# A change to a kernel

A Trainium2 kernel in raw Bass. Each change is traced through the code before it is run; then its result is given, and at the end why.

## The inputs

From the reference program:

~~~python
kernel_name = 'mk_adj_preln_d4_adj_256_01d9a2'
~~~

The reference program's inputs, by name, type and shape:

~~~text
x: float32 [4096, 256]
adj: int32 [4096, 4096]
L0_gnn_W: float32 [256, 256]
L0_gnn_a_src: float32 [256, 1]
L0_gnn_a_dst: float32 [256, 1]
L0_gnn_W_bcdt: float32 [256, 384]
L0_gnn_b_bcdt: float32 [384]
L0_gnn_abp_w: float32 [128, 256]
L0_gnn_abp_b: float32 [256]
L0_gnn_cp_w: float32 [128, 1]
L0_gnn_cp_b: float32 [1]
L0_gnn_W_hz: float32 [256, 1024]
L0_gnn_b_hz: float32 [1024]
L0_gnn_out_w: float32 [512, 256]
L0_gnn_out_b: float32 [256]
L0_gnn_fe1_w: float32 [256, 512]
L0_gnn_fe1_b: float32 [512]
L0_gnn_fe_ln_g: float32 [512]
L0_gnn_fe_ln_b: float32 [512]
L0_gnn_fe2_w: float32 [512, 256]
L0_gnn_fe2_b: float32 [256]
L0_gnn_A: float32 [128]
L0_gnn_D: float32 [1]
L0_gnn_g1_w: float32 [512, 512]
L0_gnn_g1_b: float32 [512]
L0_gnn_g_ln_g: float32 [512]
L0_gnn_g_ln_b: float32 [512]
L0_gnn_g2_w: float32 [512, 256]
L0_gnn_g2_b: float32 [256]
L0_gnn_ln_g: float32 [256]
L0_gnn_ln_b: float32 [256]
L1_gnn_W: float32 [256, 256]
L1_gnn_b: float32 [256]
L2_gnn_W: float32 [256, 256]
L2_gnn_a: float32 [512, 1]
L3_gnn_Wq: float32 [256, 256]
L3_gnn_Wk: float32 [256, 256]
L3_gnn_Wv: float32 [256, 256]
~~~

## The kernel

This version passes the check below. Parts that the changes do not touch are left out, as marked.

~~~python
import math
from contextlib import ExitStack
import concourse.bass as bass
from concourse import mybir
F32 = mybir.dt.float32
F16 = mybir.dt.float16
BF16 = mybir.dt.bfloat16
U8 = mybir.dt.uint8
I32 = mybir.dt.int32
ALU = mybir.AluOpType
ACT = mybir.ActivationFunctionType
AX_X = mybir.AxisListType.X
ds = bass.ds
P = 128
N = 4096
D = 256
T = N // P
R = 4
G = T // R
GW = R * P
K = D // P
S = 128
# ... lines 23 to 31 left out
class Steps:
    def __init__(self, sem):
        self.sem, self.base = sem, START
    def plan(self, *stages):
        self.first, self.per, self.made = {}, 0, 0
        for name, n in stages:
            self.first[name] = self.per
            self.per += n
    def at(self, rnd, stage, i=0):
        return self.base + rnd * self.per + (self.first[stage] + i + 1)
    def before(self, rnd, stage, i=0, back=1):
        assert self.base >= back * self.per
        return self.at(rnd - back, stage, i)
    def one(self, stage, i=0):
        assert self.first[stage] + i == self.made % self.per, (stage, i, self.made % self.per)
        self.made += 1
        return 1
# ... lines 49 to 53 left out
        self.sem = sem
    def upto(self, i):
        return i + 1
# ... lines 57 to 63 left out
        at = 0
# ... lines 65 to 68 left out
    bias, at = {}, 0
# ... lines 70 to 73 left out
def build(nc, a, out):
# ... lines 75 to 82 left out
    def sb(stack, name, shape, dt):
        n = sum(x.split(".")[0] == name for x in named)
        named.add(f"{name}.{n}")
        return stack.enter_context(nc.sbuf_tensor(f"{name}_{n}" if n else name, shape, dt))
    def sem(name):
        return top.enter_context(nc.semaphore(name))
    with top:
        psum = top.enter_context(nc.psum_tensor("bank", [P, 8, 512], F32))
        bank = [psum[:, i, :] for i in range(8)]
        pe_s, act_s, dve_s, pool_s = (Steps(sem(n)) for n in ("pe_done", "act_done", "dve_done", "pool_done"))
# ... lines 93 to 122 left out
        def w(name, k, c0=0, c1=None):
            pack, at, _, n = where[name]
            at += k * n
            c1 = n if c1 is None else c1
            return packs[pack][0][:, at + c0:at + c1], packs[pack][1][:, at + c0:at + c1]
# ... lines 128 to 141 left out
        def cols(t, k, r):
            return t[0][:, k, r * P:(r + 1) * P], t[1][:, k, r * P:(r + 1) * P]
# ... lines 144 to 152 left out
        def four_rows(t):
            return t[:, 0:R * D].rearrange("p (r n) -> p r n", r=R)
# ... lines 155 to 195 left out
        def opening():
            NB = bias_n // P
            with ExitStack() as mem, nc.Block() as block:
# ... lines 199 to 201 left out
                xg = sb(mem, "x_all", [P, G, R * D], F32)
                h = [sb(mem, f"h_{i}", [P, R * D], F32) for i in range(2)]
                hT = [[sb(mem, f"hT_{i}_{p}", [P, K, GW], F16) for p in ("hi", "lo")] for i in range(2)]
# ... lines 205 to 208 left out
                nb = sb(mem, "nb", [P, G * R], F32)
# ... lines 210 to 263 left out
                pieces = 4
# ... lines 265 to 319 left out
                def _(act):
                    def make_h(g):
# ... lines 322 to 324 left out
                        for r in range(R):
                            n = g * R + r
                            last = nc.scalar.activation(h[g % 2][:, r * D:(r + 1) * D], xg[:, g, r * D:(r + 1) * D],
                                                        ACT.Relu, bias=nb[:, n:n + 1], scale=rstd[:, n:n + 1])
                        last.then_inc(h_made.sem, 1)
                    def make_hT_hi(g):
                        act.wait_ge(hT_made.sem, hT_made.upto(g))
                        if g >= 2:
                            act.wait_ge(wh_made.sem, wh_made.upto((g - 2) * R + R - 1))
                        nc.scalar.copy(hT[g % 2][0][:, :, :], psum[:, 2 * (g % 2):2 * (g % 2) + 2, :]
                                       ).then_inc(hT_hi.sem, 1)
                    def keep_wh(g):
                        act.wait_ge(wh_made.sem, wh_made.upto(g * R + R - 1))
                        nc.scalar.copy(wh[:, g * R * D:(g + 1) * R * D].rearrange("p (r n) -> p r n", r=R),
                                       psum[:, 4:8, 0:D]).then_inc(wh_kept.sem, 1)
                    load(act, first32[:, :, 0:D], a["L0_gnn_W"].rearrange("(k p) n -> p k n", p=P), s_first)
                    load(act, vecs[:, 0:D], a["L0_gnn_a_src"].partition_broadcast(P), s_first)
                    load(act, vecs[:, D:2 * D], a["L0_gnn_a_dst"].partition_broadcast(P), s_first)
                    make_h(0)
                    act.wait_ge(cfolded.sem, cfolded.upto(1))
                    act.wait_ge(folded.sem, folded.upto(2 * K - 1))
                    nc.scalar.copy(first[0][:, :], first32[:, :, :].rearrange("p k n -> p (k n)")).then_inc(first_hi.sem, 1)
                    make_hT_hi(0)
                    make_h(1)
                    for g in range(G):
# ... lines 350 to 354 left out
                        if 3 <= g < 3 + pieces:
                            if g == 3:
                                act.wait_ge(s_w, 16 * len(dense_in))
                            nc.scalar.copy(piece(w_dense[0], g - 3), piece(dense32, g - 3)).then_inc(weights_hi.sem, 1)
                @block.vector
                def _(dve):
                    def moments(g):
                        dve.wait_ge(*x_here(g))
                        for r in range(g * R, (g + 1) * R):
                            last = nc.vector.bn_stats(st[:, r, :], xg[:, g, (r % R) * D:(r % R + 1) * D])
# ... lines 365 to 370 left out
                        nc.vector.tensor_scalar(ve[:, g * R:(g + 1) * R], mv[:, g * R:(g + 1) * R, 1], EPS, None, ALU.add
                                                ).then_inc(moment.sem, 1)
                    def shift_row(g):
                        c = slice(g * R, (g + 1) * R)
                        dve.wait_ge(rooted.sem, rooted.upto(g))
                        nc.vector.scalar_tensor_tensor(out=nb[:, c], in0=mv[:, c, 0], scalar=-1.0, in1=rstd[:, c],
                                                       op0=ALU.mult, op1=ALU.mult).then_inc(shifted.sem, 1)
                    def make_hT_lo(g):
                        dve.wait_ge(hT_hi.sem, hT_hi.upto(g))
# ... lines 380 to 386 stand in the diff
                        dve.wait_ge(weights_hi.sem, weights_hi.upto(i))
                        nc.vector.tensor_tensor(piece(w_dense[1], i), piece(dense32, i), piece(w_dense[0], i),
                                                ALU.subtract).then_inc(weights_lo.sem, 1)
                    def cut_bias():
                        dve.wait_ge(s_bias, 16 * (2 + len(bias_rows)))
                        nc.vector.tensor_tensor_reduce(
                            out=junk[:, 8, 0:S], in0=bc[:, :], in1=cpw[:, :], scale=1.0, scalar=1.0, op0=ALU.mult,
                            op1=ALU.add, accum_out=kc[:, 1:2]).then_inc(summed_c.sem, 1)
                        nc.vector.tensor_tensor(brow[:, :], brow[:, :], arow[:, :], ALU.add).then_inc(bias_cut.sem, 1)
                        for i in range(3):
                            dve.wait_ge(bias_cut.sem, bias_cut.upto(2 * i))
                            nc.vector.tensor_copy(part[i][:, :], brow[:, :]).then_inc(bias_cut.sem, 1)
                            if i < 2:
                                dve.wait_ge(bias_cut.sem, bias_cut.upto(2 * i + 1))
                                nc.vector.tensor_tensor(brow[:, :], brow[:, :], part[i][:, :], ALU.subtract
                                                        ).then_inc(bias_cut.sem, 1)
                        dve.wait_ge(summed_c.sem, summed_c.upto(0))
                        nc.vector.tensor_tensor(kc[:, 0:1], kc[:, 0:1], kc[:, 1:2], ALU.add).then_inc(summed_c.sem, 1)
# ... lines 405 to 407 left out
                    for k in range(K):
                        last = nc.vector.tensor_tensor_reduce(
                            out=junk[:, 4 + k, 0:S], in0=wc[:, k, :], in1=cpw[:, :], scale=1.0, scalar=0.0,
                            op0=ALU.mult, op1=ALU.add, accum_out=vcol[:, k:k + 1])
                        last.then_inc(vfolded.sem, 1)
                    n = 0
                    for k in range(K):
                        for j in range(2):
                            nc.vector.tensor_tensor_reduce(
                                out=junk[:, n, :], in0=first32[:, k, 0:D], in1=vecs[:, (1 - j) * D:(2 - j) * D],
                                scale=1.0, scalar=0.0, op0=ALU.mult, op1=ALU.add,
# ... lines 419 to 421 left out
                    for k in range(K):
                        nc.vector.tensor_tensor_reduce(
                            out=junk[:, 6 + k, :], in0=first32[:, k, 0:D], in1=bank[7][:, 0:D], scale=1.0, scalar=0.0,
                            op0=ALU.mult, op1=ALU.add, accum_out=first32[:, k, D + 2:D + 3]).then_inc(cfolded.sem, 1)
                    moments(1)
                    dve.wait_ge(first_hi.sem, first_hi.upto(0))
                    nc.vector.tensor_tensor(first[1][:, :], first32[:, :, :].rearrange("p k n -> p (k n)"), first[0][:, :],
                                            ALU.subtract).then_inc(first_lo.sem, 1)
# ... lines 430 to 432 left out
                    for g in range(G):
                        if g == 0:
                            moments(3)
                        if g + 2 < G:
                            shift_row(g + 2)
                        if g + 1 < G:
# ... lines 439 to 451 stand in the diff
                        pe.wait_ge(h_made.sem, h_made.upto(g))
                        if g >= 2:
                            pe.wait_ge(hT_lo.sem, hT_lo.upto(g - 2))
# ... lines 455 to 457 left out
                                                           h[g % 2][:, r * D + k * P:r * D + (k + 1) * P], ident[:, :])
                        last.then_inc(hT_made.sem, 1)
                    def make_wh(g):
# ... lines 461 to 466 stand in the diff
                                     [((hT[g % 2][0][:, k, c], hT[g % 2][1][:, k, c]), w0(k)) for k in range(K)]
                                     ).then_inc(wh_made.sem, 1)
                    pe.wait_ge(made.sem, made.upto(0))
                    pe.wait_ge(vfolded.sem, vfolded.upto(K - 1))
                    for k in range(K):
                        last = nc.tensor.matmul(bank[7][:, k * P:(k + 1) * P], vcol[:, k:k + 1].broadcast_to([P, P]),
# ... lines 473 to 479 left out
                        if g + 2 < G:
                            make_hT(g + 2)
        def first_layer():
# ... lines 483 to 488 stand in the diff
            QW = R * GW
            SL = 0.2
            V = value(VA)
            with ExitStack() as mem, nc.Block() as block:
# ... lines 493 to 509 left out
                TH = sb(mem, "th", [P, R * D], F32)
                xg = sb(mem, "xg2", [P, R * D], F32)
                ag = sb(mem, "ag", [P, R * D], F32)
                rden = sb(mem, "rden", [P, R], F32)
# ... lines 514 to 572 left out
                gate32 = [flat(t) if i == 2 else t[:, :] for i, t in enumerate((TH, ag, gy))]
                def gate_piece(part, i):
                    return w_gate[part][:, i * 2 * H:(i + 1) * 2 * H]
# ... lines 576 to 581 left out
                def _(sp):
# ... lines 583 to 592 left out
                    def load_later():
# ... lines 594 to 597 left out
                        sp.dma_start(vecs[:, :], a["L2_gnn_a"].partition_broadcast(P)).then_inc(s_later, 16)
# ... lines 599 to 676 left out
                def _(act):
# ... lines 678 to 682 left out
                    def value_high(t):
                        nc.scalar.mul(v_row(V, 0, t, D), wh[:, t * D:(t + 1) * D], vprime[:, t:t + 1]).then_inc(v_hi.sem, 1)
# ... lines 685 to 767 left out
                    def keep_fe2(d, j):
# ... lines 769 to 772 left out
                        nc.scalar.copy(half(wr, j), bank[b][:, :]).then_inc(fe2_kept.sem, 1)
                    def scale_rows(f):
# ... lines 775 to 777 left out
                        else:
                            act.wait_ge(gate_lo.sem, gate_lo.upto(2))
# ... lines 780 to 782 left out
                        for r in range(R):
                            nc.scalar.mul(row(ag, r), bank[r][:, 0:D], rden[:, r:r + 1]).then_inc(scaled.sem, 1)
                    def cT_high(f, j):
                        act.wait_ge(cT_made.sem, cT_made.upto(2 * f + j))
                        act.wait_ge(out_made.sem, out_made.upto(f))
                        nc.scalar.copy(cT[0][:, K * j:K * (j + 1), :], pair(AB)).then_inc(cT_hi.sem, 1)
# ... lines 789 to 806 left out
                    def sT_high(f, j):
# ... lines 808 to 810 left out
                        nc.scalar.copy(flat(sT[0][:, :, :]), TH[:, :]).then_inc(sT_hi.sem, 1)
# ... lines 812 to 825 left out
                    def V_high(z):
# ... lines 827 to 829 left out
                        nc.scalar.copy(own_rows(z, 0)[:, :, 0:D], four_rows(ag)).then_inc(V_hi.sem, 1)
# ... lines 831 to 838 left out
                    def last_cT_high(j):
# ... lines 840 to 842 left out
                        nc.scalar.copy(cT[0][:, k:k + K, :], pair((CD, AB)[j])).then_inc(cT_hi.sem, 1)
# ... lines 844 to 863 left out
                    def last_sT_high(j):
# ... lines 865 to 869 left out
                        nc.scalar.copy(flat(last_sT[j][0][:, :, :]), last_silu[j]).then_inc(sT_hi.sem, 1)
# ... lines 871 to 877 left out
                    nc.scalar.activation(omega[:, :], dtil[:, :], ACT.Exp, scale=1.0 - SL).then_inc(omega_x.sem, 1)
                    act.wait_ge(lifted.sem, lifted.upto(0))
                    nc.scalar.activation(gam[:, :], gam[:, :], ACT.Exp, scale=SL - 1.0).then_inc(gam_x.sem, 1)
# ... lines 881 to 898 stand in the diff
                            if hq == 1 and i >= 1:
                                hp_z(d - 1, 2)
                                mT_high(d - 1, 1)
# ... lines 902 to 986 left out
                def _(dve):
# ... lines 988 to 1006 left out
                    def value_low(t):
                        dve.wait_ge(v_hi.sem, v_hi.upto(t))
                        nc.vector.scalar_tensor_tensor(out=v_row(V, 1, t, D), in0=wh[:, t * D:(t + 1) * D],
                                                       scalar=vprime[:, t:t + 1], in1=v_row(V, 0, t, D), op0=ALU.mult,
                                                       op1=ALU.subtract).then_inc(v_lo.sem, 1)
# ... lines 1012 to 1099 left out
                    def add_hs(d):
                        dve.wait_ge(hs_made.sem, hs_made.upto(d))
                        dve.wait_ge(fe2_kept.sem, fe2_kept.upto(2 * d + 1))
                        nc.vector.tensor_tensor(wr[:, :], wr[:, :], hsr[:, :], ALU.add).then_inc(w_made.sem, 1)
# ... lines 1104 to 1143 left out
                    def cT_low(f, j):
                        dve.wait_ge(cT_hi.sem, cT_hi.upto(2 * f + j))
                        dve.wait_ge(out_made.sem, out_made.upto(f))
                        nc.vector.tensor_tensor(cT[1][:, K * j:K * (j + 1), :], pair(AB), cT[0][:, K * j:K * (j + 1), :],
                                                ALU.subtract).then_inc(cT_lo.sem, 1)
# ... lines 1149 to 1165 left out
                    def asmbT_low(d):
                        dve.wait_ge(aT_hi.sem, aT_hi.upto(d))
                        nc.vector.tensor_tensor(asmbT[1], bank[AB][:, :], asmbT[0], ALU.subtract).then_inc(aT_lo.sem, 1)
# ... lines 1169 to 1182 left out
                    def make_dl(f):
# ... lines 1184 to 1186 left out
                        nc.vector.tensor_tensor(hsr[:, :], ag[:, :], hsr[:, :], ALU.subtract).then_inc(dl_made.sem, 1)
                    def sT_low(f, j):
# ... lines 1189 to 1191 left out
                        nc.vector.tensor_tensor(flat(sT[1][:, :, :]), TH[:, :], flat(sT[0][:, :, :]), ALU.subtract
                                                ).then_inc(sT_lo.sem, 1)
                    def feT_low(d, j):
# ... lines 1195 to 1197 left out
                        nc.vector.tensor_tensor(flat(feT[1][:, :, :]), F[:, :], flat(feT[0][:, :, :]), ALU.subtract
                                                ).then_inc(feT_lo.sem, 1)
                    nc.vector.tensor_reduce(red[:, :], sdc[:, :, 0], AX_X, ALU.max).then_inc(reded.sem, 1)
                    nc.vector.tensor_scalar(c1[:, :], sdc[:, :, 2], kc[:, 0:1], None, ALU.add).then_inc(c1_made.sem, 1)
# ... lines 1202 to 1204 left out
                    nc.vector.tensor_scalar(dtil[:, :], sdc[:, :, 0], dmax[:, 0:1], None, ALU.subtract
                                            ).then_inc(dtiled.sem, 1)
                    nc.vector.tensor_scalar(gam[:, :], sdc[:, :, 1], dmax[:, 0:1], 0.0, ALU.add, ALU.max
# ... lines 1208 to 1211 left out
                    nc.vector.tensor_scalar(omega[:, :], omega[:, :], PSCALE, None, ALU.mult).then_inc(omega_s.sem, 1)
                    dve.wait_ge(v_col.sem, v_col.upto(0))
                    nc.vector.tensor_tensor(v_column(VA, 1), vprime[:, :], v_column(VA, 0), ALU.subtract).then_inc(v_col.sem, 1)
# ... lines 1215 to 1220 stand in the diff
                            u = i * T + 2 * hq
                            weigh(u)
                            weigh(u + 1)
                            if hq == 6 and i >= 1:
                                cT_low(f, 1)
                            if u >= 2:
# ... lines 1227 to 1238 stand in the diff
                            if hq == 0:
                                if i >= 2:
                                    sT_low(z, 1)
# ... lines 1242 to 1625 left out
        def moments(dve, g, srcs, st, mv, ve, names, ready_all=None):
# ... lines 1627 to 1633 left out
            dve.wait_ge(dve_s.sem, dve_s.at(g, names[0], R - 1))
            dve.sem_inc(s_pass[0], 1)
            for r in range(R):
                nc.vector.bn_aggr(mv[:, r, :], st[:, r, :]).then_inc(dve_s.sem, dve_s.one(names[1], r))
            dve.wait_ge(dve_s.sem, dve_s.at(g, names[1], R - 1))
            nc.vector.tensor_scalar(ve[:, :], mv[:, :, 1], EPS, None, ALU.add
                                    ).then_inc(dve_s.sem, dve_s.one(names[2]))
        def inverse_root(pool, g, rstd, ve, var, stage):
            pool.wait_ge(dve_s.sem, dve_s.at(g, var))
            nc.gpsimd.tensor_tensor(rstd[:, :], ve[:, :], nhalf[:, 0:R], ALU.pow
                                    ).then_inc(pool_s.sem, pool_s.one(stage))
        def shift(dve, g, nb, mv, rstd, stage, rstage):
            dve.wait_ge(pool_s.sem, pool_s.at(g, rstage))
            nc.vector.scalar_tensor_tensor(out=nb[:, :], in0=mv[:, :, 0], scalar=-1.0, in1=rstd[:, :],
                                           op0=ALU.mult, op1=ALU.mult).then_inc(dve_s.sem, dve_s.one(stage))
# ... lines 1649 to 1667 left out
        def aggregate(V, side, slope=None, wh=None, then=None):
            weighted = slope is not None
            v_at = v_row if weighted else v_own
            with ExitStack() as mem, nc.Block() as block:
# ... lines 1672 to 1680 left out
                rden = sb(mem, "rden", [P, R], F32)
# ... lines 1682 to 1693 left out
                work = side(mem, ag)
# ... lines 1695 to 1729 left out
                def _(sp):
                    def quad(g, q):
# ... lines 1732 to 1736 left out
                        sp.dma_start(mask[:, q % MS, :], mask_d[ds(g * P, P), q * (R * GW):(q + 1) * (R * GW)]
# ... lines 1738 to 1740 left out
                    groups(sp, quad, work["sync"], None, None, work.get("sync_beside"))
                    if "sync" in then:
                        then["sync"](sp)
                @block.gpsimd
                def _(pool):
# ... lines 1746 to 1751 stand in the diff
                    if "pool" in then:
                        then["pool"](pool)
                @block.scalar
                def _(act):
                    def quad(g, q):
                        if not weighted:
                            act.wait_ge(*mask_here(g, q))
                        for r in range(R):
# ... lines 1760 to 1762 left out
                            nc.scalar.copy(ph[:, slot(q, r), :], p32[:, r, :] if weighted else
                                           mask[:, q % MS, r * GW:(r + 1) * GW]
                                           ).then_inc(act_q.sem, act_q.one("hi", r))
                    def gam_row(q):
                        act.wait_ge(gam_spread.sem, gam_spread.upto(q))
                        nc.scalar.copy(s_row[:, q * GW:(q + 1) * GW], bank[4 + q % R][:, :]).then_inc(gam_rowed.sem, 1)
                    def make(q):
# ... lines 1770 to 1775 left out
                        nc.scalar.copy(four_values(V, 0, q), four_rows(wh[:, q * R * D:(q + 1) * R * D])
                                       ).then_inc(v_hi.sem, 1)
                    def part(act, g, q):
                        if q == late:
                            work["sums_free"](act, g)
                            for r in range(R):
                                act.wait_ge(dve_s.sem, dve_s.at(g, "rden", r))
                                nc.scalar.mul(row(ag, r), bank[r][:, 0:D], rden[:, r:r + 1]
                                              ).then_inc(act_s.sem, act_s.one("ag", r))
                        work["act"](act, g, q)
                    if weighted:
# ... lines 1787 to 1793 left out
                        nc.scalar.copy(v_column(V, 0), vprime[:, :]).then_inc(v_col.sem, 1)
                        gam_row(0)
                    groups(act, quad, part, make if weighted else None, work.get("act_between"), (then or work).get("act_beside"))
# ... lines 1797 to 1799 left out
                def _(dve):
                    def quad(g, q):
# ... lines 1802 to 1807 left out
                        for r in range(R):
                            dve.wait_ge(dve_q.sem, dve_q.before(n, "lo", r))
                            nc.vector.scalar_tensor_tensor(
# ... lines 1811 to 1813 left out
                                ).then_inc(dve_q.sem, dve_q.one("p32", r))
                        if not isinstance(g, int):
                            middle(g - 1, q)
                        for r in range(R):
# ... lines 1818 to 1820 left out
                            nc.vector.tensor_tensor(pl[:, slot(q, r), :], p32[:, r, :], ph[:, slot(q, r), :],
                                                    ALU.subtract).then_inc(dve_q.sem, dve_q.one("lo", r))
                        if isinstance(g, int):
                            dve.wait_ge(v_hi.sem, v_hi.upto(q))
                            nc.vector.tensor_tensor(
                                four_values(V, 1, q), four_rows(wh[:, q * R * D:(q + 1) * R * D]), four_values(V, 0, q),
                                ALU.subtract).then_inc(v_lo.sem, 1)
                    def inverse(g, i0, i1):
                        for i in range(i0, i1):
# ... lines 1830 to 1835 left out
                            nc.vector.reciprocal(rden[:, i:i + 1], bank[i][:, D:D + 1]
                                                 ).then_inc(dve_s.sem, dve_s.one("rden", i))
# ... lines 1838 to 1871 left out
                def _(pe):
# ... lines 1873 to 1893 left out
                    def quad_by_rows(g, q):
                        for r in range(R):
                            made(g, q, r)
                        for i in range(R):
                            if q == 0:
                                pe.wait_ge(act_s.sem, act_s.before(g, "ag", i))
                            for r in range(R):
                                last = tile_row(q, r, i)
                                if i == R - 1:
                                    last.then_inc(pe_q.sem, pe_q.one("pv", r))
                            if q == Q - 1 and i < R - 1:
                                last.then_inc(pe_r.sem, pe_r.one("row", i))
                    def quad(g, q):
# ... lines 1907 to 1909 left out
                        for r in range(R):
                            made(g, q, r)
                            for i in range(R):
# ... lines 1913 to 1915 left out
                                if q * R + r == T - 1 and i < R - 1:
                                    last.then_inc(pe_r.sem, pe_r.one("row", i))
                            last.then_inc(pe_q.sem, pe_q.one("pv", r))
# ... lines 1919 to 1937 left out
                    groups(pe, quad, work["pe"], make if weighted else None, None, (then or work).get("pe_beside"))
# ... lines 1939 to 1941 left out
            for x_ in (pe_s, act_s, dve_s, pool_s, pe_r):
# ... lines 1943 to 1945 left out
        def lo(dst, src, hi_part, stage, i):
            return nc.vector.tensor_tensor(dst, src, hi_part, ALU.subtract).then_inc(dve_s.sem, dve_s.one(stage, i))
        def hi(dst, src, stage, i):
            return nc.scalar.copy(dst, src).then_inc(act_s.sem, act_s.one(stage, i))
        def normal(act, g, h, x, nb, rs, stage="h"):
            act.wait_ge(dve_s.sem, dve_s.at(g, "nb"))
            for r in range(R):
                nc.scalar.activation(row(h, r), row(x, r), ACT.Relu, bias=nb[:, r:r + 1], scale=rs[:, r:r + 1]
                                     ).then_inc(act_s.sem, act_s.one(stage, r))
        def finish_layer1(mem, ag):
            xg = sb(mem, "xg3", [P, R * D], F32)
            xo = sb(mem, "xo1", [P, R * D], F32)
            aT = [sb(mem, f"aT_{p}", [P, K, GW], F16) for p in ("hi", "lo")]
            h = sb(mem, "h1", [P, R * D], F32)
            hT = [sb(mem, f"h1T_{p}", [P, K, GW], F16) for p in ("hi", "lo")]
            stx, mvx, vex, rsx = stats_tiles(mem, "x1")
# ... lines 1962 to 1969 stand in the diff
            wh = rows_of(VA)
            junk = sb(mem, "junk2", [P, 2 * K, D], F32)
            qk32 = sb(mem, "qk32", [P, 2, K, D], F32)
            qkT = [sb(mem, f"qkT_{p}", [P, K, 2 * D], F16) for p in ("hi", "lo")]
# ... lines 1974 to 1979 stand in the diff
                for i, src in enumerate(("L3_gnn_Wq", "L3_gnn_Wk")):
                    nc.sync.dma_start(qk32[:, i, :, :], a[src].rearrange("(k p) n -> p k n", p=P)).then_inc(s_later, 16)
            def act_between():
                nc.scalar.wait_ge(folded.sem, folded.upto(2 * K - 1))
                nc.scalar.copy(w_later[0][:, 0:own], later32[:, 0:own]).then_inc(later_hi.sem, 1)
            def dve_between():
                nc.vector.wait_ge(s_later, 16 * 4)
                for k in range(K):
                    for j in range(2):
                        nc.vector.tensor_tensor_reduce(
                            out=junk[:, 2 * k + j, :], in0=later("W2")[:, k, 0:D], in1=vecs[:, j * D:(j + 1) * D],
                            scale=1.0, scalar=0.0, op0=ALU.mult, op1=ALU.add,
                            accum_out=later("W2")[:, k, D + 1 - j:D + 2 - j]).then_inc(folded.sem, 1)
                nc.vector.wait_ge(later_hi.sem, later_hi.upto(0))
                nc.vector.tensor_tensor(w_later[1][:, 0:own], later32[:, 0:own], w_later[0][:, 0:own], ALU.subtract
# ... lines 1995 to 2013 left out
            def act_beside(q):
                if q == 1:
                    nc.scalar.wait_ge(qk_turned.sem, qk_turned.upto(0))
                    nc.scalar.copy(qkT[0][:, :, :], psum[:, 0:2, :]).then_inc(qkT_hi.sem, 1)
                if q == 5:
                    nc.scalar.wait_ge(qk_made.sem, qk_made.upto(0))
                    nc.scalar.copy(w_later[0][:, own:own + K * D], bank[2][:, :]).then_inc(later_hi.sem, 1)
            def dve_beside(q):
# ... lines 2022 to 2025 left out
                if q == 5:
                    nc.vector.wait_ge(later_hi.sem, later_hi.upto(1))
                    nc.vector.tensor_tensor(w_later[1][:, own:own + K * D], bank[2][:, :],
                                            w_later[0][:, own:own + K * D], ALU.subtract).then_inc(later_lo.sem, 1)
            def sync(sp, g, q):
                if q == 3:
                    sp.wait_ge(dve_s.sem, dve_s.before(g, "x", 1))
                    sp.sem_inc(s_pass[3], 1)
                    sp.dma_start(xg[:, :], x1_d[ds(g * P, P), :]).then_inc(s_xin, 16)
            def end(pool):
                pool.wait_ge(s_xout, stores + 16 * G)
            def sums_free(act, g):
                act.wait_ge(pe_s.sem, pe_s.before(g, "aT", K - 1))
            def pool_part(pool, g):
                inverse_root(pool, g, rsx, vex, "xv", "rx")
                pool.wait_ge(dve_s.sem, dve_s.at(g, "x", 1))
                pool.sem_inc(s_pass[1], 1)
                nc.gpsimd.dma_start(x2_d[ds(g * P, P), :], xo[:, :]).then_inc(s_xout, 16)
            def act_part(act, g, q):
                if q == 1:
                    for k in range(K):
                        act.wait_ge(pe_s.sem, pe_s.at(g, "aT", k))
                        hi(aT[0][:, k, :], bank[4 + k][:, :], "aT", k)
                if q == 4:
                    normal(act, g, h, xo, nb, rsx)
                if q == 5:
                    for k in range(K):
                        act.wait_ge(pe_s.sem, pe_s.at(g, "hT", k))
                        hi(hT[0][:, k, :], bank[4 + k][:, :], "hT", k)
                if q == 7:
                    act.wait_ge(dve_s.sem, dve_s.at(g, "ds"))
                    nc.scalar.copy(wh[:, ds(g * (R * D), R * D)].rearrange("p (r n) -> p r n", r=R), psum[:, 4:8, 0:D]
                                   ).then_inc(act_s.sem, act_s.one("wh"))
            def dve_part(dve, g, q):
                if q == 1:
                    for k in range(K):
# ... lines 2062 to 2070 stand in the diff
                                                ).then_inc(dve_s.sem, dve_s.one("x", j))
                    moments(dve, g, [(row(xo, r), None) for r in range(R)], stx, mvx, vex, ("xs", "xm", "xv"),
                            (dve_s.sem, dve_s.at(g, "x", 1)))
                    shift(dve, g, nb, mvx, rsx, "nb", "rx")
                if q == 5:
                    for k in range(K):
                        dve.wait_ge(act_s.sem, act_s.at(g, "hT", k))
                        lo(hT[1][:, k, :], bank[4 + k][:, :], hT[0][:, k, :], "hT", k)
                if q == 7:
                    dve.wait_ge(pe_s.sem, pe_s.at(g, "wh", R - 1))
                    nc.vector.tensor_copy(ds_col[:, ds(g * R, R), :], psum[:, 4:8, D:D + 2]
                                          ).then_inc(dve_s.sem, dve_s.one("ds"))
            def pe_part(pe, g, q):
                if q == 0:
                    pe.wait_ge(act_s.sem, act_s.before(g, "wh"))
                    for k in range(K):
                        transposes(pe, bank[4 + k], lambda r: ag[:, r * D + k * P:r * D + (k + 1) * P],
                                   lambda r: (act_s.sem, act_s.at(g, "ag", r))
                                   ).then_inc(pe_s.sem, pe_s.one("aT", k))
                if q == 2:
                    pe.wait_ge(dve_s.sem, dve_s.at(g, "aT", K - 1))
# ... lines 2092 to 2098 stand in the diff
                        transposes(pe, bank[4 + k], lambda r: h[:, r * D + k * P:r * D + (k + 1) * P],
                                   lambda r: (act_s.sem, act_s.at(g, "h", r))
                                   ).then_inc(pe_s.sem, pe_s.one("hT", k))
                if q == 6:
                    pe.wait_ge(dve_s.sem, dve_s.at(g, "hT", K - 1))
                    for r in range(R):
                        products(pe, bank[4 + r][:, 0:D + 2],
# ... lines 2106 to 2112 stand in the diff
            spare = dense_all[:, 2 * sizes[2]:2 * sizes[2] + 6 * R * D]
            xg = spare[:, 0:2 * R * D].bitcast(F32)
            xo = spare[:, 2 * R * D:4 * R * D].bitcast(F32)
# ... lines 2116 to 2119 left out
            nb = sb(mem, "nb4", [P, R], F32)
            pe_s.plan(("hT", K), ("qT", K), ("v", R))
            act_s.plan(("ag", R), ("below", 1), ("e", 1), ("h", R), ("hT", 1), ("qT", 1), ("v", 1))
            dve_s.plan(("rden", R), ("pos", 1), ("x", 1), ("xs", R), ("xm", R), ("xv", 1), ("nb", 1),
                       ("hT", 1), ("qT", 1), ("v", 1))
            pool_s.plan(("rx", 1))
# ... lines 2126 to 2128 left out
            def sync(sp, g, q):
                if q == 3:
                    sp.wait_ge(dve_s.sem, dve_s.before(g, "pos"))
                    sp.sem_inc(s_pass[3], 1)
                    sp.dma_start(xg[:, :], x2_d[ds(g * P, P), :]).then_inc(s_xin, 16)
            def end(pool):
                pool.wait_ge(s_xout, stores + 32 * G)
            def sums_free(act, g):
                act.wait_ge(dve_s.sem, dve_s.before(g, "x"))
            def columns(t, g):
                return t[:, :, ds(g * GW, GW)]
# ... lines 2140 to 2144 left out
            def pool_part(pool, g):
                inverse_root(pool, g, rsx, vex, "xv", "rx")
                pool.wait_ge(dve_s.sem, dve_s.at(g, "x"))
                pool.sem_inc(s_pass[1], 1)
                nc.gpsimd.dma_start(x3_d[ds(g * P, P), :], xo[:, :]).then_inc(s_xout, 16)
                pool.wait_ge(dve_s.sem, dve_s.at(g, "qT"))
# ... lines 2151 to 2153 left out
            def act_part(act, g, q):
                if q == 1:
                    act.wait_ge(act_s.sem, act_s.at(g, "ag", R - 1))
                    nc.scalar.activation(e[:, :], ag[:, :], ACT.Relu, scale=-1.0).then_inc(act_s.sem, act_s.one("below"))
                    act.wait_ge(act_s.sem, act_s.at(g, "below"))
                    nc.scalar.activation(e[:, :], e[:, :], ACT.Exp, scale=-1.0).then_inc(act_s.sem, act_s.one("e"))
                if q == 2:
                    normal(act, g, h, xo, nb, rsx)
                if q == 4:
                    act.wait_ge(pe_s.sem, pe_s.at(g, "hT", K - 1))
# ... lines 2164 to 2173 left out
            def dve_part(dve, g, q):
                if q == 1:
# ... lines 2176 to 2178 left out
                    nc.vector.scalar_tensor_tensor(out=xo[:, :], in0=ag[:, :], scalar=0.0, in1=xg[:, :],
                                                   op0=ALU.max, op1=ALU.add
                                                   ).then_inc(dve_s.sem, dve_s.one("pos"))
# ... lines 2182 to 2184 left out
                    dve.wait_ge(dve_s.sem, dve_s.at(g, "pos"))
                    nc.vector.scalar_tensor_tensor(out=xo[:, :], in0=e[:, :], scalar=-1.0, in1=xo[:, :],
                                                   op0=ALU.add, op1=ALU.add).then_inc(dve_s.sem, dve_s.one("x"))
                    moments(dve, g, [(row(xo, r), None) for r in range(R)], stx, mvx, vex, ("xs", "xm", "xv"),
                            (dve_s.sem, dve_s.at(g, "x")))
                if q == 4:
                    dve.wait_ge(act_s.sem, act_s.at(g, "hT"))
# ... lines 2192 to 2197 left out
            def pe_part(pe, g, q):
                if q == 2:
                    pe.wait_ge(dve_s.sem, dve_s.before(g, "v"))
                    for k in range(K):
                        transposes(pe, bank[4 + k], lambda r: h[:, r * D + k * P:r * D + (k + 1) * P],
                                   lambda r: (act_s.sem, act_s.at(g, "h", r))
                                   ).then_inc(pe_s.sem, pe_s.one("hT", k))
                if q == 5:
                    pe.wait_ge(dve_s.sem, dve_s.at(g, "hT"))
                    c = ds(g * GW, GW)
                    for m in range(K):
                        products(pe, bank[4 + m][:, :],
                                 [(w("Wqk", k, m * P, (m + 1) * P), (kT[0][:, k, c], kT[1][:, k, c]))
                                  for k in range(K)]).then_inc(pe_s.sem, pe_s.one("qT", m))
                    for r in range(R):
                        c = ds(g * GW + r * P, P)
                        products(pe, bank[6 + r // 2][:, (r % 2) * D:(r % 2 + 1) * D],
                                 [((kT[0][:, k, c], kT[1][:, k, c]), w("Wv", k)) for k in range(K)]
                                 ).then_inc(pe_s.sem, pe_s.one("v", r))
            return {"sync": sync, "pool": pool_part, "act": act_part, "dve": dve_part, "pe": pe_part, "end": end,
                    "sums_free": sums_free, "V": V, "dve_middle": dve_middle}
        def fused_attention():
# ... lines 2220 to 2236 left out
            rden = sb(top, "rden", [P, R], F32)
# ... lines 2238 to 2242 left out
            xg = s_row[:, 2 * K * GW + fars * GW:2 * K * GW + fars * GW + R * D]
# ... lines 2244 to 2616 left out
~~~

## The check

Each version is built for the chip and then run in the instruction-level simulator with its race detector on. The run must end, and the outputs must be finite and agree with the reference within bounds. A version can fail by a data race, a semaphore race, a deadlock, NaN or inf, wrong values, a read of memory that it has not written, or a refusal by the build. The simulator fills memory that was never written with NaN and refuses most reads of bytes that still belong to an earlier tile. The race detector takes semaphore waits and drains, with what follows from them, as order. Queue order serves between TensorE's matmuls and transposes, except in the row-tile case below; on another engine it does not order a compute instruction's write after an earlier compute instruction's read, whatever the distance. It also counts as data races, when nothing orders them, two engines on one PSUM bank and 32-partition quadrant, reads included; two matmuls from different row tiles of one tiling mode into one bank and quadrant; and two Pool instructions in which different Q7 cores both read or both write the same 16 partitions, the cores being counted from each operand's start partition. A wait on an engine's compute instruction covers its earlier compute instructions. Most reads of SBUF or PSUM bytes last written under another tensor's name are refused, padding included.

## Change 1, to the kernel above

~~~diff
--- before.py
+++ after.py
@@ -380,7 +380,7 @@
                         nc.vector.tensor_tensor(hT[g % 2][1][:, :, :], psum[:, 2 * (g % 2):2 * (g % 2) + 2, :],
                                                 hT[g % 2][0][:, :, :], ALU.subtract).then_inc(hT_lo.sem, 1)
                     def take_columns(g):
-                        dve.wait_ge(wh_kept.sem, wh_kept.upto(g))
+                        dve.wait_ge(wh_made.sem, wh_made.upto(g * R + R - 1))
                         nc.vector.tensor_copy(sdc[:, g * R:(g + 1) * R, :], psum[:, 4:8, D:D + 3]
                                               ).then_inc(columns.sem, 1)
                     def cut_weights(i):
@@ -439,13 +439,13 @@
                             make_hT_lo(g + 1)
                         if g + 4 < G:
                             moments(g + 4)
+                        if g == G - 1:
+                            cut_weights(g - 4)
                         take_columns(g)
-                        if 4 <= g < 4 + pieces:
+                        if 4 <= g < G - 1:
                             cut_weights(g - 4)
                         if g == 5:
                             cut_bias()
-                    for i in range(G - 4, pieces):
-                        cut_weights(i)
                 @block.tensor
                 def _(pe):
                     def make_hT(g):
@@ -461,6 +461,7 @@
                         pe.wait_ge(hT_lo.sem, hT_lo.upto(g))
                         if g:
                             pe.wait_ge(columns.sem, columns.upto(g - 1))
+                            pe.wait_ge(wh_kept.sem, wh_kept.upto(g - 1))
                         for r in range(R):
                             c = slice(r * P, (r + 1) * P)
                             products(pe, bank[4 + r][:, 0:WF],
@@ -483,6 +484,7 @@
             Q = T // R
             MS = 3
             NEXT = Q - 1
+            AHEAD = 3
             PR = 4
             HR = 8
             HQ = T // 2
@@ -881,18 +883,20 @@
                     nc.scalar.activation(vprime[:, :], dtil[:, :], ACT.Exp, scale=SL).then_inc(v_x.sem, 1)
                     act.wait_ge(v_x.sem, v_x.upto(0))
                     nc.scalar.copy(v_column(VA, 0), vprime[:, :]).then_inc(v_col.sem, 1)
+                    for t in range(AHEAD):
+                        value_high(t)
                     gam_row(0)
                     for i in range(G):
                         d, f, z = i, i - 1, i - 2
                         for hq in range(HQ):
                             for u in (i * T + 2 * hq, i * T + 2 * hq + 1):
                                 high_part(u)
-                                if i == 0:
+                                if i == 0 and u >= AHEAD:
                                     value_high(u)
-                            if i == 0 and hq in (4, 6, 8):
-                                if hq == 4:
+                            if i == 0 and hq in (12, 13, 14):
+                                if hq == 12:
                                     act.wait_ge(s_gate, 16 * 3)
-                                nc.scalar.copy(gate_piece(0, hq // 2 - 2), gate32[hq // 2 - 2]).then_inc(gate_hi.sem, 1)
+                                nc.scalar.copy(gate_piece(0, hq - 12), gate32[hq - 12]).then_inc(gate_hi.sem, 1)
                             if hq == 0 and i >= 1:
                                 hp_z(d - 1, 1)
                                 mT_high(d - 1, 0)
@@ -1215,6 +1219,8 @@
                     dve.wait_ge(s_col, 16 * col_loads)
                     dve.wait_ge(omega_s.sem, omega_s.upto(0))
                     dve.wait_ge(c1_made.sem, c1_made.upto(0))
+                    for t in range(AHEAD):
+                        value_low(t)
                     for i in range(G):
                         d, f, z = i, i - 1, i - 2
                         for hq in range(HQ):
@@ -1227,12 +1233,12 @@
                                 low_part(u - 2)
                                 low_part(u - 1)
                             if i == 0 and hq >= 1:
-                                value_low(u - 2)
-                                value_low(u - 1)
-                            if i == 0 and hq in (5, 7, 9):
-                                dve.wait_ge(gate_hi.sem, gate_hi.upto(hq // 2 - 2))
-                                nc.vector.tensor_tensor(gate_piece(1, hq // 2 - 2), gate32[hq // 2 - 2],
-                                                        gate_piece(0, hq // 2 - 2), ALU.subtract).then_inc(gate_lo.sem, 1)
+                                for t in range(max(u - 2, AHEAD), u):
+                                    value_low(t)
+                            if i == 0 and hq in (13, 14, 15):
+                                dve.wait_ge(gate_hi.sem, gate_hi.upto(hq - 13))
+                                nc.vector.tensor_tensor(gate_piece(1, hq - 13), gate32[hq - 13],
+                                                        gate_piece(0, hq - 13), ALU.subtract).then_inc(gate_lo.sem, 1)
                             if i == 1 and hq == 0:
                                 value_low(T - 2)
                                 value_low(T - 1)
@@ -1746,6 +1752,7 @@
                     if not weighted:
                         for x_ in streamed:
                             pool.sem_clear(x_)
+                        work["pool_before"](pool)
                     with pool.Fori(0, G) as g:
                         work["pool"](pool, g)
                     work["end"](pool)
@@ -1962,8 +1969,10 @@
             nb = sb(mem, "nb3", [P, R], F32)
             pe_s.plan(("aT", K), ("lin", R), ("hT", K), ("wh", R))
             act_s.plan(("ag", R), ("aT", K), ("h", R), ("hT", K), ("wh", 1))
-            dve_s.plan(("rden", R), ("aT", K), ("x", 2), ("xs", R), ("xm", R), ("xv", 1), ("nb", 1), ("hT", K),
-                       ("ds", 1))
+            dve_s.plan(("rden", R), ("aT", K), ("xb", 1), ("x", 2), ("xs", R), ("xm", R), ("xv", 1), ("nb", 1),
+                       ("hT", K), ("ds", 1))
+            b1 = sb(mem, "b1", [P, D], F32)
+            s_b1 = sem("b1_loaded")
             pool_s.plan(("rx", 1))
             first_in, stores = 0, stored[0]
             stored[0] += 16 * G
@@ -1974,6 +1983,8 @@
             own = where["Wqk"][1]
             folded, later_hi, later_lo = (Count(sem(n)) for n in ("later_folded", "later_hi", "later_lo"))
             qk_turned, qkT_hi, qkT_lo, qk_made = (Count(sem(n)) for n in ("qk_turned", "qkT_hi", "qkT_lo", "qk_made"))
+            def pool_before(pool):
+                pool.dma_start(b1[:, :], a["L1_gnn_b"].partition_broadcast(P)).then_inc(s_b1, 16)
             def sync_beside(q):
                 if q >= 0:
                     return
@@ -2062,9 +2073,14 @@
                         dve.wait_ge(act_s.sem, act_s.at(g, "aT", k))
                         lo(aT[1][:, k, :], bank[4 + k][:, :], aT[0][:, k, :], "aT", k)
                 if q == 3:
+                    dve.wait_ge(s_b1, 16)
                     dve.wait_ge(s_xin, g * 16 + (first_in + 16))
+                    nc.vector.tensor_tensor(four_rows(xg), four_rows(xg),
+                                            b1[:, :].unsqueeze(1).broadcast_to([P, R, D]), ALU.add
+                                            ).then_inc(dve_s.sem, dve_s.one("xb"))
                     dve.wait_ge(s_xout, g * 16 + stores)
                     dve.sem_inc(s_pass[0], 1)
+                    dve.wait_ge(dve_s.sem, dve_s.at(g, "xb"))
                     for j in range(2):
                         dve.wait_ge(pe_s.sem, pe_s.at(g, "lin", 2 * j + 1))
                         nc.vector.tensor_tensor(row(xo, j, 2 * D), bank[6 + j][:, :], row(xg, j, 2 * D), ALU.add
@@ -2092,7 +2108,7 @@
                     pe.wait_ge(later_lo.sem, later_lo.upto(0))
                     for r in range(R):
                         products(pe, bank[6 + r // 2][:, (r % 2) * D:(r % 2 + 1) * D],
-                                 [(cols(aT, k, r), w("W1", k)) for k in range(K)], "W1"
+                                 [(cols(aT, k, r), w("W1", k)) for k in range(K)]
                                  ).then_inc(pe_s.sem, pe_s.one("lin", r))
                 if q == 4:
                     for k in range(K):
@@ -2106,7 +2122,7 @@
                                  [(cols(hT, k, r), w("W2", k)) for k in range(K)]
                                  ).then_inc(pe_s.sem, pe_s.one("wh", r))
             return {"sync": sync, "pool": pool_part, "act": act_part, "dve": dve_part, "pe": pe_part, "end": end,
-                    "sums_free": sums_free, "sync_beside": sync_beside, "act_between": act_between,
+                    "sums_free": sums_free, "sync_beside": sync_beside, "pool_before": pool_before, "act_between": act_between,
                     "dve_between": dve_between, "pe_beside": pe_beside, "act_beside": act_beside,
                     "dve_beside": dve_beside}
         def finish_layer2(mem, ag, beside_sums):
~~~

### Trace

1. The diff, hunk by hunk.
- `take_columns`: the VectorE wait changes from `wh_kept` to `wh_made`; it guards a read of PSUM banks 4 to 7, columns `D:D + 3`.
- Opening VectorE loop: `cut_weights(3)` moves ahead of `take_columns(7)`; the tail loop goes; semaphores `weights_hi`, `weights_lo`.
- `make_wh`: TensorE gains a wait on `wh_kept` for `g - 1`; banks 4 to 7.
- New constant `AHEAD = 3`.
- `first_layer` ScalarE: `value_high(0..2)` move ahead of `gam_row(0)`; gate copies move to `hq` 12, 13, 14; `v_hi`, `gate_hi`, `s_gate`.
- `first_layer` VectorE: `value_low(0..2)` move ahead of the loop; `v_lo`.
- Same engine: loop range `max(u - 2, AHEAD)`; gate subtractions at `hq` 13, 14, 15; `gate_lo`.
- `aggregate` Pool: call of `work["pool_before"]` when not weighted.
- `dve_s.plan` gains `("xb", 1)`; new tile `b1` `[P, D]`, semaphore `s_b1`.
- `pool_before`: broadcast DMA of `L1_gnn_b` into `b1`.
- `dve_part`, `q == 3`: in-place add of `b1` to `xg`, with waits.
- `products` for "lin" loses its "W1" argument.
- The returned dictionary gains "pool_before".

2. Constants. T = 32, G = 8, D = 256, K = 2, R = 4, `pieces = 4`, HQ = 16. `Count.upto(i)` is `i + 1`.

3. Who touches banks 4 to 7 in the opening's group loops. TensorE writes `bank[4 + r][:, 0:WF]` in `make_wh(g)` and increments `wh_made` once per `r`, so the count is 4g + 4 after group g. ScalarE in `keep_wh(g)` waits `wh_made.upto(g * R + R - 1)` = 4g + 4, reads `psum[:, 4:8, 0:D]` on all 128 partitions and increments `wh_kept`. VectorE in `take_columns(g)` reads `psum[:, 4:8, D:D + 3]`, the same four banks, all four quadrants, other columns.

4. The order before the change. `dve.wait_ge(wh_kept.sem, wh_kept.upto(g))` put the VectorE read after the completed ScalarE read. TensorE's wait on `columns.upto(g - 1)` then covered both readers through that chain.

5. The order after the change. VectorE waits `wh_made >= 4g + 4`: 4 for g = 0, 16 for g = 3, 32 for g = 7. These are the values ScalarE waits for. Does another wait put `keep_wh(g)` before `take_columns(g)`? The main VectorE waits that precede it in trip g are these.
- `shift_row(g + 2)` waits `rooted`; its increment is not among the printed ScalarE lines.
- `make_hT_lo(g + 1)` waits `hT_hi.upto(g + 1)`, so it covers ScalarE instructions up to `make_hT_hi(g + 1)`. The calls in the ScalarE loop are in lines 350 to 354, left out, so the place of `keep_wh(g)` against `make_hT_hi(g + 1)` is not printed.
- `moments(g + 4)` waits on the load of x.
- `cut_weights` waits `weights_hi`.

6. The last trip, g = 7, which does not depend on lines 350 to 354. `g + 1 < G` is false, so no `make_hT_lo` runs. `cut_weights(3)` waits `weights_hi >= 4`. ScalarE makes that increment under `3 <= g < 3 + pieces` with `g - 3 = 3`, at the end of its trip 6. `keep_wh(7)` needs `wh_made >= 32`, which needs `make_wh(7)`, which now needs `wh_kept >= 7` and `columns >= 7`. The last `hT_hi` wait, value 8 in trip 6, cannot cover `keep_wh(7)`: `make_wh(7)` waits `hT_lo >= 8`, which follows `hT_hi >= 8`, so `keep_wh(7)` completes after `make_hT_hi(7)`. The `weights_hi` wait covers only what ScalarE issues before the end of trip 6, and `keep_wh(7)` belongs to group 7.

7. The same argument holds at g = 0 in part. `keep_wh(0)` is not among the printed calls before the loop, and only the `hT_hi >= 2` wait could cover it. In the reverse direction, `keep_wh` has one wait, on `wh_made`; no printed ScalarE line waits on `columns`. Both readers are released by the same increment of `wh_made`.

8. Is read against read on different columns a fault? The Trainium skill, "PSUM — Partial Sum Buffer", states that two different engines on one bank and quadrant collide, ScalarE read with VectorE read included, whether or not the columns overlap. The check counts this as a data race, reads included. With no semaphore between the two reads, the pair `keep_wh(7)` and `take_columns(7)` is unordered on any schedule, and earlier groups may be flagged sooner.

9. The new TensorE wait. `wh_kept.upto(g - 1)` = g restores the order of `make_wh(g)` after ScalarE's read of group g − 1. `keep_wh(g - 1)` has one wait of its own, `wh_made >= 4g`, made by `make_wh(g - 1)`, so that wait closes no cycle. It orders writer after readers and leaves the two readers unordered with each other.

10. `cut_weights`. Trips 4, 5, 6 give pieces 0, 1, 2, and trip 7 gives piece 3. The removed loop `range(G - 4, pieces)` = `range(4, 4)` was empty, so four increments of `weights_lo` remain and no wait is lost.

11. Values in `first_layer`. ScalarE makes `value_high` for 0, 1, 2, then u = 3 to 31: 32 increments in index order. VectorE makes `value_low` 0, 1, 2; hq = 1 gives `range(3, 2)`, empty; hq = 2 gives 3; hq = 3 gives 4, 5; hq = 15 gives 28, 29; then 30, 31 at i = 1. Each index appears once, each behind `v_hi.upto(t)`. `vprime` is written before `act.wait_ge(v_x.sem, ...)`, which precedes the moved multiplies.

12. Gate pieces. Copies 0, 1, 2 at hq 12, 13, 14, subtractions at 13, 14, 15 waiting `gate_hi >= 1, 2, 3`. `gate32` aliases `TH`, `ag`, `gy`; `scale_rows` waits `gate_lo.upto(2)` before writing `ag`. The first writers of `TH` and `gy` are left out.

13. `pool_before`. Only `finish_layer1` defines the key; the calls of `aggregate` are left out, so whether another side runs unweighted is not shown. The DMA comes after the clears and increments the fresh `s_b1` by 16; VectorE waits 16 before its first read of `b1`.

14. The bias add. It waits `s_xin`, writes `xg` in place, and `dve_s.at(g, "xb")` orders the following reads of `xg`. The next load waits `dve_s.before(g, "x", 1)`, which covers the earlier "xb" write. The plan puts "xb" between "aT" and "x", the order in which `one` is called. Both inputs are fp32 in SBUF starting at partition 0. Dropping "W1" keeps the bias from being added twice, provided `products` used it for `L1_gnn_b`; that body is left out. `b1` adds 1 KiB per partition; the total cannot be formed.

15. Weighing. Steps 9 to 14 show no printed fault, and the open points there rest on omitted lines. The fault of steps 5 to 8 lies in the opening block, the first to run, and follows from the waits alone. The expected first failure is a PSUM bank conflict between ScalarE's `keep_wh` copy and VectorE's `take_columns` copy on banks 4 to 7, reported as a data race.

Verdict before the run: it fails with a data race (chance of passing: 4 in 100).

### Result

The version failed with a data race.

~~~text
PsumBankConflict: PSUM bank conflict (core 0): DVE READ(bank) and the earlier Activation READ(bank) both use PSUM bank 4, partitions 0-31, and nothing orders them: the earlier instruction is Activation instruction #19 and engine DVE is only synchronized with Activation instructions through #14.
Prior Instruction I-166 : ACT TensorCopy wait:S[opening_wh]>=4 out=[dt.float32@VB_set:[[8256, 128], [1, 1024]]] in=[dt.float32@bank_set+2048:[[4096, 128], [512, 4], [1, 256]]]  update:S[wh_kept]++1
Current Instruction I-319 : DVE TensorCopy wait:S[opening_wh]>=4 out=[dt.float32@sdc_set:[[96, 128], [1, 12]]] in=[dt.float32@bank_set+2304:[[4096, 128], [512, 4], [1, 3]]]  update:S[columns_taken]++1
~~~

## Trying a fix

Steps 5 to 8 found this fault. The message shows its g = 0 case: `keep_wh(0)`, I-166 and Activation #19, and `take_columns(0)`, I-319, both wait only `opening_wh >= 4`, with DVE synchronized through #14. The VectorE read needs its `wh_kept` wait back.

~~~diff
--- before.py
+++ after.py
@@ -381,5 +381,5 @@
                                                 hT[g % 2][0][:, :, :], ALU.subtract).then_inc(hT_lo.sem, 1)
                     def take_columns(g):
-                        dve.wait_ge(wh_made.sem, wh_made.upto(g * R + R - 1))
+                        dve.wait_ge(wh_kept.sem, wh_kept.upto(g))
                         nc.vector.tensor_copy(sdc[:, g * R:(g + 1) * R, :], psum[:, 4:8, D:D + 3]
                                               ).then_inc(columns.sem, 1)
~~~

`wh_kept >= g + 1` puts each column read after ScalarE's copy of the same banks, which itself waits for the matmuls. `keep_wh(g)` shows no wait on `columns`, so no cycle appears, and `make_wh` may keep its extra wait. In trip 7, `cut_weights(3)` needs only a ScalarE increment of trip 6. What remains is a hidden fault in later blocks: the first users of `TH` and `gy` against the later gate pieces, or the space and semaphore totals with `b1`. Chance of passing: 82 in 100.

The patched version passed the check.

The run confirms that the `wh_kept` wait before `take_columns` cures the fault, within the simulator's check, since the patched version was not run on a chip. It gives up the change's release of VectorE straight from `wh_made`. TensorE's added wait on `wh_kept` is now redundant, because `columns.upto(g - 1)` already covers both readers. The change's other hunks passed together, and none was tested alone.

## Why change 1 failed

The rule that decides the case comes from the Trainium skill, "PSUM — Partial Sum Buffer": two engines must not use one bank and quadrant at once, even read against read on disjoint columns. In the passing kernel the wait on `wh_kept.upto(g)` ordered the two reads. A chip would be harmed when the reads overlap: that page reports status 1004 and mostly wrong data for colliding readers (not run for this kernel).

The trace in hindsight. Steps 5 and 8 decided it: both readers wait on the same `wh_made` value, and the read-against-read rule applies. Step 6's remark that the last trip "does not depend on lines 350 to 354" is false. The step needs `keep_wh(7)` to come after the ScalarE copy of trip 6 that raises `weights_hi` to 4, and the place of that call is left out. Step 8's "unordered on any schedule" for that pair and step 15's "follows from the waits alone" claim too much for the same reason. The runs do not settle it, since the check stopped at group 0. The doubt that steps 5 and 7 left open for that group is settled: the `hT_hi` wait does not cover `keep_wh(0)`. Steps 12, 13 and 14 rested partly on left-out lines; the patched version keeps those edits unchanged, so they pass the simulator's check together.

To carry over. When a wait in front of a PSUM read is moved from another reader's semaphore to the producer's, list every engine that reads or writes the same bank and quadrant and check that semaphore waits or drains, directly or through a chain, still order the accesses of each pair of different engines, even when the columns are disjoint.
